# A change to a kernel

A Trainium2 kernel in raw Bass for eight cores. Each change is traced through the code before it is run; then its result is given, and at the end why.

## The inputs

From the reference program:

~~~python
kernel_name = 'mk_seq_postln_d1_jaxref_1024_d92851'
def setup_inputs(seed: int = 0):
    np.random.seed(seed)
    _w = jnp.asarray
    def _L0_attn_setup():
        import jax, jax.numpy as jnp
        import numpy as np
        import math
        D_MODEL = 1024
        N_HEADS = 16
        D_K = D_MODEL // N_HEADS
        MAX_REL = 32
        key = jax.random.key(seed)
        ks = jax.random.split(key, 8)
        B, S = (8, 1024)
        x = jax.random.normal(ks[0], (B, S, D_MODEL), dtype=jnp.float32)
        scale = 1.0 / math.sqrt(D_MODEL)
        Wq = jax.random.normal(ks[1], (D_MODEL, D_MODEL), dtype=jnp.float32) * scale
        Wk = jax.random.normal(ks[2], (D_MODEL, D_MODEL), dtype=jnp.float32) * scale
        Wv = jax.random.normal(ks[3], (D_MODEL, D_MODEL), dtype=jnp.float32) * scale
        Wo = jax.random.normal(ks[4], (D_MODEL, D_MODEL), dtype=jnp.float32) * scale
        b_o = jnp.zeros((D_MODEL,), dtype=jnp.float32)
        rel_k_emb = jax.random.normal(ks[5], (2 * MAX_REL + 1, D_K), dtype=jnp.float32) * 0.02
        rel_v_emb = jax.random.normal(ks[6], (2 * MAX_REL + 1, D_K), dtype=jnp.float32) * 0.02
        return {'x': x, 'Wq': Wq, 'Wk': Wk, 'Wv': Wv, 'Wo': Wo, 'b_o': b_o, 'rel_k_emb': rel_k_emb, 'rel_v_emb': rel_v_emb}
    _L0_attn_in = _L0_attn_setup()
    def _L0_ffn_setup():
        import jax, jax.numpy as jnp
        import numpy as np
        B, S, D_MODEL, D_HIDDEN = (4, 2048, 1024, 4096)
        def act_quant(x):
            scale = 127.0 / jnp.clip(jnp.max(jnp.abs(x), axis=-1, keepdims=True), 1e-05)
            return jnp.clip(jnp.round(x * scale), -128, 127) / scale
        def weight_quant(w):
            scale = 1.0 / jnp.clip(jnp.mean(jnp.abs(w)), 1e-05)
            return jnp.clip(jnp.round(w * scale), -1, 1) / scale
        def bit_linear(x, w):
            xq = x + jax.lax.stop_gradient(act_quant(x) - x)
            wq = w + jax.lax.stop_gradient(weight_quant(w) - w)
            return jnp.einsum('bsd,hd->bsh', xq, wq)
        def depthwise_conv1d(x_bcl, w, b):
            y = jax.lax.conv_general_dilated(x_bcl, w, window_strides=(1,), padding=[(1, 1)], dimension_numbers=('NCH', 'OIH', 'NCH'), feature_group_count=x_bcl.shape[1])
            return y + b[None, :, None]
        key = jax.random.key(seed)
        ks = jax.random.split(key, 5)
        lim1 = 1.0 / np.sqrt(D_MODEL)
        lim2 = 1.0 / np.sqrt(D_HIDDEN)
        limc = 1.0 / np.sqrt(3.0)
        return {'x': jax.random.normal(ks[0], (B, S, D_MODEL), dtype=jnp.float32), 'w1': jax.random.uniform(ks[1], (D_HIDDEN, D_MODEL), jnp.float32, -lim1, lim1), 'conv_w': jax.random.uniform(ks[2], (D_HIDDEN, 1, 3), jnp.float32, -limc, limc), 'conv_b': jax.random.uniform(ks[3], (D_HIDDEN,), jnp.float32, -limc, limc), 'w2': jax.random.uniform(ks[4], (D_MODEL, D_HIDDEN), jnp.float32, -lim2, lim2)}
    _L0_ffn_in = _L0_ffn_setup()
    _d = {
        "L0_attn_x": _L0_attn_in["x"],
        "L0_attn_Wq": _L0_attn_in["Wq"],
        "L0_attn_Wk": _L0_attn_in["Wk"],
        "L0_attn_Wv": _L0_attn_in["Wv"],
        "L0_attn_Wo": _L0_attn_in["Wo"],
        "L0_attn_b_o": _L0_attn_in["b_o"],
        "L0_attn_rel_k_emb": _L0_attn_in["rel_k_emb"],
        "L0_attn_rel_v_emb": _L0_attn_in["rel_v_emb"],
        "L0_ffn_w1": _L0_ffn_in["w1"],
        "L0_ffn_conv_w": _L0_ffn_in["conv_w"],
        "L0_ffn_conv_b": _L0_ffn_in["conv_b"],
        "L0_ffn_w2": _L0_ffn_in["w2"],
    }
    _x0 = _d["L0_attn_x"]
    _d["L0_attn_x"] = jax.random.normal(jax.random.fold_in(jax.random.key(seed), 1), (8, 2048, 1024), dtype=_x0.dtype)
    del _x0
    return _d
~~~

## The kernel

This version passes the check below. Parts that the changes do not touch are left out, as marked.

~~~python
import numpy as np
import concourse.bass as bass
import concourse.mybir as mybir
from contextlib import ExitStack
from concourse.bass_utils import run_bass_kernel_spmd
F32 = mybir.dt.float32
BF16 = mybir.dt.bfloat16
FP8 = mybir.dt.float8e4
AF = mybir.ActivationFunctionType
ALU = mybir.AluOpType
AX = mybir.AxisListType.X
RND_C = 1.5 * 2 ** 23
LOW = -3.0e38
S, D, H, DH = 2048, 1024, 16, 4096
NT, KC, HC = S // 128, D // 128, DH // 128
NPAIR = 32
LAG = 20
NSTEP = 16 * NPAIR + LAG
NPT = 6
WIN = 192
CW = WIN + 96
CPAD = 8 * CW + 96
LP = 320
USLOT = 4 * 128 * (LP + 1)
FSLOT = 8 * 128 * LP
SB_BYTES = 212832
ABS_AT = 24
WS_AT = 44
class Prog:
    def __init__(self):
        self.nc = bass.Bass("TRN2", target_bir_lowering=False)
        self._dram()
        self._sbuf()
        self._psum()
        self._count()
# ... lines 36 to 56 left out
    def _sbuf(self):
        nc = self.nc
        arena = nc.alloc_sbuf_tensor("arena", [128, SB_BYTES], mybir.dt.uint8)
        base = nc.lookup_mloc(arena).addr
        top = [base]
        def at(name, cols, dtype, alias=None, rows=128):
            n = (cols * mybir.dt.size(dtype) + 31) & ~31
            off = top[0] if alias is None else alias
            if alias is None:
                top[0] += n
            return nc.alloc_sbuf_tensor_at(name, [rows, cols], dtype, offset=off)
        o_kt, o_qt, o_vh, o_vl, o_a = (base + 32768 * i for i in range(5))
        o_w = o_a + 65536
        top[0] = o_w
        self.kt = at("kt", 8 * S, BF16, o_kt)
        self.qt = at("qt", 8 * S, BF16, o_qt)
# ... lines 73 to 78 left out
        K = 1024
        self.pt = at("pt", NPT * 1024, BF16, o_a)
        self.pw = at("pw", 8 * WIN, BF16, o_a + 12 * K)
        self.ut = at("ut", 2 * 1024, BF16, o_a + 15 * K)
        self.mrow = at("mrow", 2 * 512, BF16, o_a + 19 * K)
        self.mcol = at("mcol", 512, BF16, o_a + 21 * K)
        self.rec = at("rec", 512, F32, o_a + 22 * K)
        self.fbuf = at("fbuf", 2 * 8 * WIN, BF16, o_a + 53 * K)
        self.cb = [at("cb%d" % i, CPAD, BF16, o_a + o * K) for i, o in enumerate((24, 59, 48))]
        self.mx = at("mx", 2 * 48, F32, o_a + 29 * K)
        self.m8 = at("m8", 24, F32, o_a + 29 * K + 384)
        self.onesf = at("onesf", 128, F32, o_a + 29 * K + 512)
        self.xr = [at("xr%d" % i, D, F32, o_a + o * K) for i, o in enumerate((24, 0, 4))]
        self.bob = at("bob", D, F32, o_a + 28 * K)
# ... lines 93 to 111 left out
        self.ident = at("ident", 128, BF16)
        self.identf = at("identf", 128, F32)
        self.gk = at("gk", WIN, BF16)
        self.rvd = at("rvd", 128, BF16)
        self.dmix = at("dmix", 64, BF16)
        self.sel = [at("sel%d" % i, 128, BF16) for i in range(3)]
        self.selw = at("selw", WIN, BF16)
        self.onesb = at("onesb", 64, BF16)
        self.rv64 = at("rv64", 64, F32)
        self.rv0 = at("rv0", 64, F32)
# ... lines 122 to 125 left out
        self.st = at("st", 24, F32)
        self.q2 = at("q2", 20, F32)
        assert top[0] - base <= SB_BYTES, top[0] - base
    def _psum(self):
        nc = self.nc
        self.pss = [nc.alloc_psum_tensor("pss%d" % i, [128, 1024], F32) for i in range(3)]
        self.psc = nc.alloc_psum_tensor("psc", [128, 512], F32)
        self.psm = nc.alloc_psum_tensor("psm", [128, 512], F32)
    def bank(self, i):
        if i < 6:
            return self.pss[i // 2][:, (i % 2) * 512:(i % 2) * 512 + 512]
        return self.psc[:, :] if i == 6 else self.psm[:, :]
    def _count(self):
        self.ej, n = {}, 0
# ... lines 140 to 142 left out
        for T in range(NSTEP):
            a, s = divmod(T, 16)
            b, u = divmod(T - LAG, 16)
            if 0 <= b < NPAIR:
                self.ej["S", b, u] = n
                n += 2
            if a + 1 < NPAIR and s < 4:
                self.ej["F", a + 1, s] = n
                n += 1
            if 0 <= b < NPAIR and u < 4:
                self.ej["W", b, u] = n
                n += 1
# ... lines 155 to 157 left out
            if T == WS_AT + 2:
                self.ej["ws", 0, 0] = n
                n += 1
    def rbank(self, j):
        return self.bank(j % 3)
    def ebank(self, j):
        return self.bank(3 + j % 3)
    def window(self, t):
        return (32 if t == 0 else 0), (160 if t == NT - 1 else WIN)
    def kinds(self, g, u):
        r = u - 4 * g
        if r <= -2:
            return ((1, 0, 512),)
        if r >= 3:
            return ((0, 0, 512),)
        c = 128 * (r + 1)
        return tuple(k for k in ((0, 0, c), (2, c, c + 128), (1, c + 128, 512)) if k[1] < k[2])
# ... lines 175 to 191 left out
    def dve_consts(self, e):
# ... lines 193 to 201 left out
        e.memset(self.sel[2][:, 0:96], 1.0)
        e.memset(self.sel[2][:, 96:128], 0.0)
        e.memset(self.dmix[:, :], 0.0)
        e.memset(self.selw[:, :], 0.0)
        e.memset(self.sel[0][:, :], 0.0).then_inc(s["c_set"], 1)
        e.wait_ge(s["c_set"], 2)
        for r in (0, 64):
            e.memset(self.sel[2][r:r + 2, 96:128], 1.0)
            e.memset(self.sel[0][r:r + 2, :], 1.0)
            e.memset(self.selw[r:r + 2, :], 1.0)
        e.wait_ge(s["c_in"], 16 * 5)
        e.tensor_scalar(self.gk[:, 0:128], bass.AP(self.rkt, 0, [[65, 128], [0, 128]]),
                        self.rkt[:, 64:65], None, ALU.subtract)
# ... lines 215 to 218 left out
    def gp_consts(self, e):
        s = self.sem
        e.wait_ge(s["c_set"], 2)
        e.affine_select(self.ident[:, :], self.ident[:, :], [[-1, 128]],
                        ALU.is_equal, 0.0, base=0, channel_multiplier=1)
        e.affine_select(self.identf[:, :], self.identf[:, :], [[-1, 128]],
                        ALU.is_equal, 0.0, base=0, channel_multiplier=1).then_inc(s["c_ident"], 1)
    def gp_load(self, e):
        s = self.sem
        def weight(dst, src, sem):
            for i in range(4):
                e.dma_start(out=dst[:, i * 2048:(i + 1) * 2048],
                            in_=bass.AP(src, i * 256 * D, [[D, 128], [128 * D, 2], [1, D]])
                            ).then_inc(s[sem], 16)
        def columns(nb):
            for i in range(2):
                e.dma_start(out=bass.AP(self.xt, i * 4 * S + nb * 512, [[KC * S, 128], [S, 4], [1, 512]]),
                            in_=bass.AP(self.xt_in, i * 512 * S + nb * 512, [[S, 128], [128 * S, 4], [1, 512]])
                            ).then_inc(s["x_in%d" % nb], 16)
# ... lines 238 to 274 left out
    def on_act(self, i):
        return i < ABS_AT and i % 2 == 0
    def proj_free(self, e, i):
        if self.on_act(i):
            e.wait_ge(self.sem["proj_act"], i // 2 + 1)
        else:
            e.wait_ge(self.sem["proj_dve"], sum(1 for k in range(i + 1) if not self.on_act(k)))
    def proj_dst(self, i):
        t, nb, p = (self.kt if i < 32 else self.qt), (i % 32) // 8, i % 8
        return t[:, p * S + nb * 512: p * S + nb * 512 + 512]
    def act_proj(self, e):
        s = self.sem
        for i in range(0, ABS_AT, 2):
            e.wait_ge(s["proj_ps"], i + 1)
            e.activation(self.proj_dst(i), self.bank(i % 8), AF.Copy,
                         scale=1.0 if i < 32 else 0.125).then_inc(s["proj_act"], 1)
        for i in range(64):
            e.wait_ge(s["a_in%d" % (i % 3)], 16 * (i // 3 + 1))
            w = self.wst[:, i % 3 * 1024: i % 3 * 1024 + 1024]
            e.activation(w, w, AF.Abs, accum_out=self.wsum[:, i:i + 1]).then_inc(s["w_abs"], 1)
    def sp_abs(self, e):
        s = self.sem
        e.wait_ge(s["z_out"], 16 * 5)
        e.wait_ge(s["wq_in"], 64)
        for i in range(64):
            if i >= 3:
                e.wait_ge(s["w_abs"], i - 2)
            self.load_w(e, i, s["a_in%d" % (i % 3)])
    def load_w(self, e, i, sem):
        o = self.wst[:, i % 3 * 1024: i % 3 * 1024 + 1024]
        if i < 32:
            kc, c = i // 4, i % 4 * 1024
            e.dma_start(out=o, in_=self.w1_in[kc * 128:(kc + 1) * 128, c:c + 1024]).then_inc(sem, 16)
        else:
            hc = i - 32
            e.dma_start(out=o, in_=self.w2_in[hc * 128:(hc + 1) * 128, :]).then_inc(sem, 16)
    def dve_proj(self, e):
        s = self.sem
        for i in range(64):
# ... lines 314 to 319 left out
            e.tensor_scalar(self.proj_dst(i), self.bank(i % 8), 1.0 if i < 32 else 0.125, None,
                            ALU.mult).then_inc(s["proj_dve"], 1)
        for i in range(64, 96):
            tt, hf = (i - 64) // 2, i % 2
# ... lines 324 to 330 left out
    def q0(self, pr):
        return (pr % 8) * S + (pr // 8) * 512
    def pe_rel(self, e, pr, i):
        s = self.sem
        j = self.ej["F", pr, i]
        if j >= 3:
            e.wait_ge(s["e_done"], j - 2)
        hs = slice(i // 2 * 64, i // 2 * 64 + 64)
        for k in range(2):
            q = self.q0(pr) + (i % 2 * 2 + k) * 128
            m = e.matmul(self.ebank(j)[:, k * WIN:(k + 1) * WIN], self.qt[hs, q:q + 128], self.gk[hs, :],
                         start=(k == 0), stop=(k == 1))
        m.then_inc(s["e_ps"], 1)
    def pe_first(self, e, T):
        s = self.sem
        pr, st = divmod(T, 16)
        tl, c = divmod(st, 4)
        t = (pr // 8) * 4 + tl
        w0, w1 = self.window(t)
        base = 128 * t - 32
        a, b = max(base + w0, 512 * c), min(base + w1, 512 * c + 512)
        if st == 0:
            e.wait_ge(s["c_skew%d" % (pr % 3)], 32 * (pr // 3 + 1))
        last = [None, None]
        for hp in range(2):
            j = 2 * T + hp
            if j >= 3:
                e.wait_ge(s["mx"], j - 2)
            hs = slice(hp * 64, hp * 64 + 64)
            p = (pr % 8) * S
            last[hp] = e.matmul(self.rbank(j), self.qt[hs, p + t * 128: p + t * 128 + 128],
                                self.kt[hs, p + c * 512: p + c * 512 + 512], start=True, stop=a >= b)
        if a < b:
            for hp in range(2):
                cb = 96 + (hp * 4 + tl) * CW + a - base
                last[hp] = e.matmul(self.rbank(2 * T + hp)[:, a - 512 * c: b - 512 * c], self.ident[:, :],
                                    self.cb[pr % 3][:, cb: cb + b - a], start=False, stop=True)
        for hp in range(2):
            last[hp].then_inc(s["r_ps"], 1)
    def pe_second(self, e, pr, u):
        s = self.sem
        g, p = pr // 8, (pr % 8) * S
        j = self.ej["S", pr, u]
        q = self.q0(pr)
        last = [None, None]
        for hp in range(2):
            if j + hp >= 3:
                e.wait_ge(s["e_done"], j + hp - 2)
            hs = slice(hp * 64, hp * 64 + 64)
            e.matmul(self.ebank(j + hp), self.kt[hs, p + u * 128: p + u * 128 + 128],
                     self.qt[hs, q:q + 512], start=True, stop=False)
        for tl in range(4):
            d = u - 4 * g - tl
            if abs(d) > 1:
                continue
            for hp in range(2):
                cb = (hp * 4 + tl) * CW + 128 * (d + 1)
                e.matmul(self.ebank(j + hp)[:, tl * 128:tl * 128 + 128],
                         self.cb[pr % 3][:, cb:cb + 128], self.ident[:, :], start=False, stop=False)
        if u == 0:
            e.wait_ge(s["e_done"], self.ej["M", pr, 0] + 1)
        for kind, c0, c1 in self.kinds(g, u):
            for hp in range(2):
                r = slice(hp * 64, hp * 64 + 64)
                o = pr % 2 * 512
                last[hp] = e.matmul(self.ebank(j + hp)[:, c0:c1], self.sel[kind][r, :],
                                    self.mrow[r, o + c0:o + c1], start=False, stop=(c1 == 512))
        for hp in range(2):
            last[hp].then_inc(s["e_ps"], 1)
    def pe_window(self, e, pr, i):
        s = self.sem
        hp = i // 2
        j = self.ej["W", pr, i]
        hs = slice(hp * 64, hp * 64 + 64)
        e.wait_ge(s["e_done"], j - 2)
        for k in range(2):
            tl = i % 2 * 2 + k
            t = (pr // 8) * 4 + tl
            w0, w1 = self.window(t)
            o = self.ebank(j)[:, k * WIN + w0:k * WIN + w1]
            q, kb = self.q0(pr) + tl * 128, (pr % 8) * S + 128 * t - 32
            cb, mr = 96 + (hp * 4 + tl) * CW, pr % 2 * 512 + tl * 128
            e.matmul(o, self.qt[hs, q:q + 128], self.kt[hs, kb + w0:kb + w1], start=True, stop=False)
            e.matmul(o, self.ident[:, :], self.cb[pr % 3][:, cb + w0:cb + w1], start=False, stop=False)
            m = e.matmul(o, self.mrow[hs, mr:mr + 128], self.selw[hs, 0:w1 - w0], start=False, stop=True)
        m.then_inc(s["e_ps"], 1)
    def pe_mrow(self, e, pr):
        s = self.sem
        j = self.ej["M", pr, 0]
        e.wait_ge(s["e_done"], j - 2)
        e.wait_ge(s["m"], 7 * (pr + 1))
        for tl in range(4):
            m = e.matmul(self.ebank(j)[:, tl * 128:tl * 128 + 128], self.mcol[:, tl * 128:tl * 128 + 128],
                         self.ident[:, :], start=True, stop=True)
        m.then_inc(s["e_ps"], 1)
    def pe_av(self, e, pr, u):
        s = self.sem
        e.wait_ge(s["e_done"], self.ej["S", pr, u] + 2)
        if u == 0 and pr:
            e.wait_ge(s["nrm"], pr)
            e.wait_ge(s["ln"], 2 * pr - 1)
        vb, pb = u * D + (pr % 8) * 128, (16 * pr + u) % NPT * 1024
        for kind, c0, c1 in self.kinds(pr // 8, u):
# ... lines 434 to 440 left out
        for hp in range(2):
# ... lines 442 to 444 left out
    def pe_band(self, e, pr):
        s = self.sem
        for hp in range(2):
            e.wait_ge(s["ut%d" % hp], 32 * (pr + 1))
            for blk in range(2):
                ub = hp * 1024 + blk * 512
                m = e.matmul(self.psc[hp * 64:hp * 64 + 64, :], self.rvd[:, blk * 64:blk * 64 + 64],
                             self.ut[:, ub:ub + 512], start=False, stop=(blk == 1))
        m.then_inc(s["av"], 1)
    def pe_attention(self, e):
# ... lines 455 to 462 left out
        for T in range(NSTEP + 1):
            a, st = divmod(T, 16)
            b, u = divmod(T - LAG, 16)
            if 0 <= b < NPAIR:
                self.pe_second(e, b, u)
            if a < NPAIR:
                self.pe_first(e, T)
            if a + 1 < NPAIR and st < 4:
                self.pe_rel(e, a + 1, st)
            if 0 <= b < NPAIR and u < 4:
                self.pe_window(e, b, u)
            if 1 <= a <= NPAIR and st == 2:
                self.pe_mrow(e, a - 1)
            if T == WS_AT + 2:
                j = self.ej["ws", 0, 0]
                e.wait_ge(s["e_done"], j - 2)
                e.wait_ge(s["w_sc"], 1)
                e.matmul(self.ebank(j)[:, 0:2], self.onesf[:, :], self.sw[:, 6:8],
                         start=True, stop=True).then_inc(s["e_ps"], 1)
            if u == 0 and b >= 1:
                self.pe_av(e, b - 1, 15)
                self.pe_band(e, b - 1)
            if 0 <= b < NPAIR and u >= 2:
                if u == 2:
                    self.pe_av(e, b, 0)
                self.pe_av(e, b, u - 1)
    def act_rel(self, e, pr, i):
        s = self.sem
        j = self.ej["F", pr, i]
        e.wait_ge(s["e_ps"], j + 1)
        if pr >= 2 and i == 0:
            e.wait_ge(s["f_out"], 32 * (pr - 1))
        o = ((pr % 2) * 8 + 2 * i) * WIN
        e.activation(self.fbuf[:, o:o + 2 * WIN], self.ebank(j)[:, 0:2 * WIN], AF.Copy).then_inc(s["e_done"], 1)
    def act_exp(self, e, pr, u, hp):
        s = self.sem
        j, n = self.ej["S", pr, u] + hp, 16 * pr + u
        e.wait_ge(s["e_ps"], j + 1)
        if n >= NPT:
            e.wait_ge(s["avs"], n - NPT + 1)
        o = n % NPT * 1024 + hp * 512
        e.activation(self.pt[:, o:o + 512], self.ebank(j), AF.Exp).then_inc(s["e_done"], 1)
    def act_window(self, e, pr, i):
        s = self.sem
        j, hp = self.ej["W", pr, i], i // 2
        e.wait_ge(s["e_ps"], j + 1)
        if i % 2 == 0:
            e.wait_ge(s["u_out%d" % hp], 16 * pr)
        t = (pr // 8) * 4 + i % 2 * 2
        c0, c1 = self.window(t)[0], WIN + self.window(t + 1)[1]
        o = 2 * i * WIN
        e.activation(self.pw[:, o + c0:o + c1], self.ebank(j)[:, c0:c1], AF.Exp).then_inc(s["e_done"], 1)
    def act_mrow(self, e, pr):
        s = self.sem
        j = self.ej["M", pr, 0]
        e.wait_ge(s["e_ps"], j + 1)
        if pr >= 2:
            e.wait_ge(s["av"], pr - 1)
        o = pr % 2 * 512
        e.activation(self.mrow[:, o:o + 512], self.ebank(j), AF.Copy).then_inc(s["e_done"], 1)
    def act_ln(self, e, pr):
        s = self.sem
        e.wait_ge(s["avs"], 16 * pr + 16)
        if pr:
            e.wait_ge(s["nrm"], pr)
        e.activation(self.rec[:, :], self.psm[:, :], AF.Ln).then_inc(s["ln"], 1)
    def act_inv(self, e, pr):
        s = self.sem
        e.wait_ge(s["ln"], 2 * pr + 1)
        e.activation(self.rec[:, :], self.rec[:, :], AF.Exp, scale=-1.0).then_inc(s["ln"], 1)
    def act_attention(self, e):
        s = self.sem
# ... lines 535 to 537 left out
        for T in range(NSTEP + 2):
            a, st = divmod(T, 16)
            b, u = divmod(T - LAG, 16)
            if 0 <= b < NPAIR:
                self.act_exp(e, b, u, 0)
            if u == 1 and b >= 1:
                self.act_ln(e, b - 1)
            if 0 <= b < NPAIR:
                self.act_exp(e, b, u, 1)
            if u == 1 and b >= 1:
                self.act_inv(e, b - 1)
            if a + 1 < NPAIR and st < 4:
                self.act_rel(e, a + 1, st)
            if 0 <= b < NPAIR and u < 4:
                self.act_window(e, b, u)
            if 1 <= a <= NPAIR and st == 2:
                self.act_mrow(e, a - 1)
            if T == WS_AT + 2:
                j = self.ej["ws", 0, 0]
                e.wait_ge(s["e_ps"], j + 1)
                e.activation(self.sw[:, 8:10], self.ebank(j)[:, 0:2], AF.Copy).then_inc(s["e_done"], 1)
    def mxcol(self, pr, hp, tl, c):
        return ((pr % 2 * 2 + hp) * 4 + tl) * 6 + c
    def dve_max(self, e, T):
        s = self.sem
        pr, st = divmod(T, 16)
        tl, c = divmod(st, 4)
        g = pr // 8
        edge = 128 * (4 * g + tl) - 32
        for hp in range(2):
            j = 2 * T + hp
            b = self.rbank(j)
            o = self.mxcol(pr, hp, tl, 0)
            e.wait_ge(s["r_ps"], j + 1)
            k = min(max(edge - 512 * c, 0), 512)
            if k:
                r = e.reduce_max(self.mx[:, o + c:o + c + 1], b[:, 0:k], axis=AX)
            if k < 512:
                n = o + c + (2 if tl == 0 else 1) if k == 0 else o + g + 1
                r = e.reduce_max(self.mx[:, n:n + 1], b[:, k:512], axis=AX)
            r.then_inc(s["mx"], 1)
    def dve_rowmax(self, e, pr):
        s, g = self.sem, pr // 8
        k = 7 * pr
        far, near, m = (self.m8[:, 8 * i:8 * i + 8] for i in range(3))
        mx = self.mx[:, pr % 2 * 48:pr % 2 * 48 + 48].rearrange("p (t c) -> p t c", c=6)
        dl = bass.AP(self.cb[pr % 3], 96, [[CPAD, 128], [CW, 8]])
        def col(i):
            return bass.AP(self.mcol, i, [[512, 128], [64, 2], [128, 4]])
        e.wait_ge(s["mx"], 32 * (pr + 1))
        if pr:
            e.wait_ge(s["m"], 7 * pr)
        e.reduce_max(far, mx[:, :, 0:g + 1], axis=AX).then_inc(s["m"], 1)
        e.reduce_max(near, mx[:, :, g + 1:6], axis=AX).then_inc(s["m"], 1)
        e.wait_ge(s["m"], k + 1)
        e.tensor_add(far, far, dl).then_inc(s["m"], 1)
        if pr:
            e.wait_ge(s["e_ps"], self.ej["M", pr - 1, 0] + 1)
        e.tensor_copy(col(2), dl.rearrange("p (h t) -> p h t", t=4)).then_inc(s["m"], 1)
        e.wait_ge(s["m"], k + 3)
        e.tensor_max(m, far, near).then_inc(s["m"], 1)
        e.wait_ge(s["m"], k + 5)
        e.tensor_scalar(col(0), m.rearrange("p (h t) -> p h t", t=4), -1.0, None, ALU.mult).then_inc(s["m"], 1)
        e.wait_ge(s["m"], k + 6)
        e.scalar_tensor_tensor(col(1), m.rearrange("p (h t) -> p h t", t=4), -1.0, col(0), ALU.mult,
                               ALU.subtract).then_inc(s["m"], 1)
    def dve_normalise(self, e, pr):
        s = self.sem
        e.wait_ge(s["av"], pr + 1)
        e.wait_ge(s["ln"], 2 * pr + 2)
        q = self.q0(pr)
        e.tensor_mul(self.qt[:, q:q + 512], self.psc[:, :], self.rec[:, :]).then_inc(s["nrm"], 1)
    def dve_attention(self, e):
        s = self.sem
# ... lines 612 to 616 left out
        e.memset(self.mx[:, :], LOW)
        e.memset(self.pw[:, :], 0.0).then_inc(s["a_set"], 1)
        e.wait_ge(s["a_set"], 1)
        for T in range(NSTEP + 2):
            a, st = divmod(T, 16)
            b, u = divmod(T - LAG, 16)
            if a < NPAIR:
                if st == 0 and a in (16, 24):
                    g = a // 8
                    e.wait_ge(s["m"], 7 * a)
                    e.memset(bass.AP(self.mx, g, [[96, 128], [48, 2], [24, 2]]), LOW).then_inc(s["mlow"], 1)
                    e.wait_ge(s["mlow"], g - 1)
                if st == 0 and a >= 2:
                    e.wait_ge(s["m"], 7 * (a - 1))
                self.dve_max(e, T)
                if st == 15:
                    self.dve_rowmax(e, a)
# ... lines 634 to 646 left out
    def dve_wscale(self, e):
        s, sw = self.sem, self.sw
        e.wait_ge(s["e_done"], self.ej["ws", 0, 0] + 1)
        e.tensor_scalar(sw[:, 0:2], sw[:, 8:10], 1.0 / (D * DH), 1e-5, ALU.mult,
                        ALU.max).then_inc(s["w_sc"], 2)
        e.wait_ge(s["w_sc"], 3)
        e.reciprocal(sw[:, 2:4], sw[:, 0:2]).then_inc(s["w_sc"], 1)
        e.tensor_scalar(sw[:, 4:6], sw[:, 0:2], 1.0 / 127.0, None, ALU.mult).then_inc(s["w_sc"], 1)
    def gp_ternary(self, e):
        s = self.sem
# ... lines 657 to 660 left out
        for i in range(64):
# ... lines 662 to 665 left out
            e.wait_ge(s["w_in%d" % m], 16 * (i // 3 + 1))
            e.tensor_scalar(w, w, self.sw[:, c:c + 1], RND_C, ALU.mult, ALU.add).then_inc(s["w_tern"], 1)
            e.wait_ge(s["w_tern"], 3 * i + 1)
            e.tensor_scalar(w, w, RND_C, -1.0, ALU.subtract, ALU.max).then_inc(s["w_tern"], 1)
            e.wait_ge(s["w_tern"], 3 * i + 2)
            e.tensor_scalar(o, w, 1.0, None, ALU.min).then_inc(s["w_tern"], 1)
            e.wait_ge(s["w_tern"], 3 * i + 3)
            if i < 32:
# ... lines 674 to 681 left out
    def sp_rel_out(self, e, pr, hp):
        s = self.sem
        e.wait_ge(s["e_done"], self.ej["F", pr, 2 * hp + 1] + 1)
        if pr >= 2 and hp == 0:
            e.wait_ge(s["c_skew%d" % ((pr - 2) % 3)], 32 * ((pr - 2) // 3 + 1))
        par = pr % 2
        e.dma_start(out=bass.AP(self.f_d, par * FSLOT + hp * 4 * 128 * LP, [[LP, 128], [128 * LP, 4], [1, WIN]]),
                    in_=bass.AP(self.fbuf, (par * 8 + 4 * hp) * WIN, [[16 * WIN, 128], [WIN, 4], [1, WIN]])
                    ).then_inc(s["f_out"], 16)
    def sp_rel_back(self, e, pr):
        s, par = self.sem, pr % 2
        e.wait_ge(s["f_out"], 32 * (pr + 1))
        if pr >= 3:
            e.wait_ge(s["av"], pr - 2)
        for hp in range(2):
            e.dma_start(out=bass.AP(self.cb[pr % 3], 96 + 4 * hp * CW, [[CPAD, 128], [CW, 4], [1, WIN]]),
                        in_=bass.AP(self.f_d, par * FSLOT + hp * 4 * 128 * LP + 127,
                                    [[LP - 1, 128], [128 * LP, 4], [1, WIN]])).then_inc(s["c_skew%d" % (pr % 3)], 16)
    def sp_window(self, e, pr, hp):
        s, par = self.sem, pr % 2
        e.wait_ge(s["e_done"], self.ej["W", pr, 2 * hp + 1] + 1)
        if pr == 24 and hp == 0:
            e.wait_ge(s["a_set"], 2)
        if pr >= 2:
            e.wait_ge(s["ut%d" % hp], 32 * (pr - 1))
        e.dma_start(out=bass.AP(self.u_d, (par * 2 + hp) * USLOT + 127, [[LP, 128], [128 * (LP + 1), 4], [1, WIN]]),
                    in_=bass.AP(self.pw, hp * 4 * WIN, [[8 * WIN, 128], [WIN, 4], [1, WIN]])
                    ).then_inc(s["u_out%d" % hp], 16)
    def sp_band(self, e, pr, hp):
        s, par = self.sem, pr % 2
        e.wait_ge(s["u_out%d" % hp], 16 * (pr + 1))
        if pr:
            e.wait_ge(s["av"], pr)
        for blk in range(2):
            o = hp * 1024 + blk * 512
            e.dma_start(out=self.ut[:, o:o + 512],
                        in_=bass.AP(self.u_d, (par * 2 + hp) * USLOT + blk * 128, [[LP + 1, 512], [1, 128]]),
                        transpose=True).then_inc(s["ut%d" % hp], 16)
    def sp_attention(self, e):
        s = self.sem
        e.wait_ge(s["proj_dve"], 96 - ABS_AT // 2)
        e.wait_ge(s["a_set"], 1)
        for hp in range(2):
# ... lines 725 to 739 left out
    def gp_oproj(self, e):
        s = self.sem
        e.wait_ge(s["bo_in"], 16)
        for tt in range(NT):
            x = self.xr[tt % 3][:, :]
            e.wait_ge(s["xr_in%d" % (tt % 3)], 16 * (tt // 3 + 1))
            e.tensor_add(x, x, self.bob[:, :]).then_inc(s["xb"], 1)
    def sp_oproj(self, e):
        s = self.sem
        e.wait_ge(s["av"], NPAIR)
        e.dma_start(out=self.bob[:, :], in_=bass.AP(self.bo_in, 0, [[0, 128], [1, D]])).then_inc(s["bo_in"], 16)
        for tt in range(3):
# ... lines 752 to 756 left out
        e.dma_start(out=self.cbi[:, :], in_=self.cb_in[:, :]).then_inc(s["cwb_in"], 16)
        e.wait_ge(s["nrm"], NPAIR)
        for i in range(4):
            e.dma_start(out=self.w1q[:, i * 8192:(i + 1) * 8192],
                        in_=self.w1q_d[:, i * 8192:(i + 1) * 8192]).then_inc(s["w1q_in"], 16)
        for tt in range(NT):
# ... lines 763 to 766 left out
            e.dma_start(out=self.xqt[:, :].rearrange("p (k t) -> p k t", t=S)[:, :, tt * 128:(tt + 1) * 128],
                        in_=self.xq[:, tt % 2 * D: tt % 2 * D + D], transpose=True).then_inc(s["xqt%d" % (tt % 2)], 16)
            if tt + 3 < NT:
                e.wait_ge(s["x1_out%d" % (tt % 3)], 16 * (tt // 3 + 1))
                e.dma_start(out=self.xr[tt % 3][:, :],
                            in_=self.x_in[(tt + 3) * 128:(tt + 4) * 128, :]).then_inc(s["xr_in%d" % (tt % 3)], 16)
    def pe_oproj(self, e):
        s = self.sem
        e.wait_ge(s["wo_in"], 64)
        e.wait_ge(s["nrm"], NPAIR)
        for tt in range(NT):
            if tt >= 3:
# ... lines 779 to 786 left out
    def dve_norm1(self, e):
        s, st = self.sem, self.st
        for tt in range(NT):
# ... lines 790 to 803 left out
            e.wait_ge(s["n1"], k + 3)
            e.tensor_scalar(x, x, st[:, 12:13], st[:, 14:15], ALU.subtract, ALU.mult).then_inc(s["n1"], 1)
            e.wait_ge(s["n1"], k + 4)
            e.tensor_reduce(st[:, 15:16], x, axis=AX, op=ALU.max,
                            apply_absolute_value=True).then_inc(s["n1"], 1)
            e.wait_ge(s["n1"], k + 5)
            e.tensor_scalar(st[:, 16:17], st[:, 15:16], 1e-5, None, ALU.max).then_inc(s["n1"], 1)
# ... lines 811 to 821 left out
    def f1bank(self, f):
        return (self.pss[0][:, 0:512], self.pss[0][:, 512:1024], self.pss[1][:, 0:512])[f % 3]
    def f2bank(self, tl):
        return (self.pss[1][:, 512:1024], self.pss[2][:, 0:512], self.pss[2][:, 512:1024], self.psc[:, :])[tl]
    def sp_w2(self, e, q):
        s = self.sem
        if q >= 3:
            e.wait_ge(s["f2"], q - 2)
        c = q % 8 * 4096
        e.dma_start(out=self.w2s[:, q % 3 * 4096: q % 3 * 4096 + 4096],
                    in_=self.w2q_d[:, c:c + 4096]).then_inc(s["w2_in%d" % (q % 3)], 16)
# ... lines 833 to 855 left out
        for tl in range(4):
            e.wait_ge(s["out%d" % tl], 64)
    def pe_f1(self, e, f):
        s = self.sem
        b, hc = f // HC, f % HC
        if f >= 3:
            e.wait_ge(s["cv"], 2 * (f - 2))
        for kc in range(KC):
            m = e.matmul(self.f1bank(f), self.w1q[:, kc * DH + hc * 128: kc * DH + hc * 128 + 128],
                         self.xqt[:, kc * S + b * 512: kc * S + b * 512 + 512],
                         start=(kc == 0), stop=(kc == KC - 1))
        m.then_inc(s["f1"], 1)
# ... lines 868 to 889 left out
        for tl in range(4):
# ... lines 891 to 894 left out
        for tl in range(4):
# ... lines 896 to 919 left out
    def act_ident(self, e, f):
        s = self.sem
        b, hc = f // HC, f % HC
        e.wait_ge(s["f1"], f + 1)
        if b:
            e.wait_ge(s["q"], HC * (b - 1) + hc // 2 * 2 + 2)
        e.activation(self.h2[:, hc * 512:(hc + 1) * 512], self.f1bank(f), AF.Identity,
                     bias=self.cbi[:, hc:hc + 1], scale=self.cw[:, HC + hc:HC + hc + 1]).then_inc(s["id"], 1)
    def act_silu(self, e, b, j):
        s = self.sem
        e.wait_ge(s["hl"], 8 * b + j + 1)
        h = self.h2[:, j * 2048:(j + 1) * 2048]
        e.activation(h, h, AF.Silu).then_inc(s["si"], 1)
# ... lines 933 to 945 left out
    def act_sd2(self, e, b):
        s = self.sem
        e.wait_ge(s["n2"], 13 * b + 8)
        e.activation(self.n2s[:, 8:12], bass.AP(self.n2s, 1, [[16, 128], [2, 4]]), AF.Sqrt,
                     bias=self.epsc[:, :]).then_inc(s["sd2"], 1)
    def act_norm1(self, e):
        s = self.sem
        for tt in range(NT):
            e.wait_ge(s["n1"], 9 * tt + 2)
            e.activation(self.st[:, 20:21], self.st[:, 13:14], AF.Sqrt,
                         bias=self.epsc[:, :]).then_inc(s["sd1"], 1)
# ... lines 957 to 1017 left out
        for st in range(2):
# ... lines 1019 to 1029 left out
    def dve_out(self, e, b, hf):
        s = self.sem
        e.wait_ge(s["f2"], 8 * b + 4 * hf + 4)
        for tl in range(4):
            if hf == 0:
                e.wait_ge(s["y_in%d" % tl], 16 * (b + 1))
            y = self.y[:, tl * D + hf * 512: tl * D + hf * 512 + 512]
            e.scalar_tensor_tensor(y, self.f2bank(tl), self.a2[b % 2][:, tl:tl + 1], y, ALU.mult,
                                   ALU.add).then_inc(s["ev"], 1)
    def dve_stats2(self, e, b):
        s, st, n2 = self.sem, self.st, self.n2s
        e.wait_ge(s["ev"], 8 * b + 8)
        for tl in range(4):
            y = self.y[:, tl * D:(tl + 1) * D]
            if tl:
                e.wait_ge(s["n2"], 13 * b + 2 * tl)
            e.bn_stats(st[:, 0:6], y[:, 0:512])
            e.bn_stats(st[:, 6:12], y[:, 512:1024]).then_inc(s["n2"], 1)
            e.wait_ge(s["n2"], 13 * b + 2 * tl + 1)
            e.bn_aggr(n2[:, 2 * tl:2 * tl + 2],
                      st[:, 0:12].rearrange("p (a c) -> p a c", c=6)).then_inc(s["n2"], 1)
    def dve_norm2(self, e, b):
        s, n2 = self.sem, self.n2s
        e.wait_ge(s["sd2"], b + 1)
        e.reciprocal(n2[:, 12:16], n2[:, 8:12]).then_inc(s["n2"], 1)
        e.wait_ge(s["n2"], 13 * b + 9)
        for tl in range(4):
            y = self.y[:, tl * D:(tl + 1) * D]
            e.tensor_scalar(y, y, n2[:, 2 * tl:2 * tl + 1], n2[:, 12 + tl:13 + tl], ALU.subtract,
                            ALU.mult).then_inc(s["n2"], 1)
# ... lines 1060 to 1090 left out
    SEMS = """c_in c_set c_ready c_ident z_out a_set wk_in wq_in wv_in wo_in x_in0 x_in1 x_in2 x_in3
# ... lines 1092 to 1096 left out
    def build(self):
        nc = self.nc
        self.a2 = [self.q2[:, 12:16], self.q2[:, 16:20]]
        with ExitStack() as ctx:
            self.sem = {n: ctx.enter_context(nc.semaphore("s_" + n)) for n in self.SEMS}
            block = ctx.enter_context(nc.Block())
            @block.tensor
            def _(e):
                self.pe_proj(e)
                self.pe_attention(e)
                self.pe_oproj(e)
                self.pe_ffn(e)
            @block.scalar
            def _(e):
                self.act_proj(e)
                self.act_attention(e)
                self.act_norm1(e)
                self.act_ffn(e)
            @block.vector
            def _(e):
                self.dve_consts(e)
                self.dve_proj(e)
                self.dve_attention(e)
                self.dve_norm1(e)
                self.dve_ffn(e)
            @block.sync
            def _(e):
                self.sp_consts(e)
                self.sp_abs(e)
                self.sp_attention(e)
                self.sp_oproj(e)
                self.sp_ffn(e)
            @block.gpsimd
            def _(e):
                self.gp_load(e)
                self.gp_ternary(e)
                self.gp_oproj(e)
        return nc
_PROG_CACHE = {}
def get_nc():
    if "nc" not in _PROG_CACHE:
        _PROG_CACHE["nc"] = Prog().build()
    return _PROG_CACHE["nc"]
# ... lines 1140 to 1168 left out
~~~

## The check

Each version is built for the chip and then run in the instruction-level simulator with its race detector on. The run must end, and the outputs must be finite and agree with the reference within bounds. A version can fail by a data race, a semaphore race, a deadlock, NaN or inf, wrong values, a read of memory that it has not written, or a refusal by the build. The simulator fills memory that was never written with NaN and refuses most reads of bytes that still belong to an earlier tile. The race detector takes semaphore waits and drains, with what follows from them, as order. Queue order serves between TensorE's matmuls and transposes, except in the row-tile case below; on another engine it does not order a compute instruction's write after an earlier compute instruction's read, whatever the distance. It also counts as data races, when nothing orders them, two engines on one PSUM bank and 32-partition quadrant, reads included; two matmuls from different row tiles of one tiling mode into one bank and quadrant; and two Pool instructions in which different Q7 cores both read or both write the same 16 partitions, the cores being counted from each operand's start partition. A wait on an engine's compute instruction covers its earlier compute instructions. Most reads of SBUF or PSUM bytes last written under another tensor's name are refused, padding included.

## Change 1, to the kernel above

~~~diff
--- before.py
+++ after.py
@@ -86,7 +86,7 @@
         self.fbuf = at("fbuf", 2 * 8 * WIN, BF16, o_a + 53 * K)
         self.cb = [at("cb%d" % i, CPAD, BF16, o_a + o * K) for i, o in enumerate((24, 59, 48))]
         self.mx = at("mx", 2 * 48, F32, o_a + 29 * K)
-        self.m8 = at("m8", 24, F32, o_a + 29 * K + 384)
+        self.m8 = at("m8", 32, F32, o_a + 29 * K + 384)
         self.onesf = at("onesf", 128, F32, o_a + 29 * K + 512)
         self.xr = [at("xr%d" % i, D, F32, o_a + o * K) for i, o in enumerate((24, 0, 4))]
         self.bob = at("bob", D, F32, o_a + 28 * K)
@@ -115,7 +115,6 @@
         self.rvd = at("rvd", 128, BF16)
         self.dmix = at("dmix", 64, BF16)
         self.sel = [at("sel%d" % i, 128, BF16) for i in range(3)]
-        self.selw = at("selw", WIN, BF16)
         self.onesb = at("onesb", 64, BF16)
         self.rv64 = at("rv64", 64, F32)
         self.rv0 = at("rv0", 64, F32)
@@ -202,13 +201,11 @@
         e.memset(self.sel[2][:, 0:96], 1.0)
         e.memset(self.sel[2][:, 96:128], 0.0)
         e.memset(self.dmix[:, :], 0.0)
-        e.memset(self.selw[:, :], 0.0)
         e.memset(self.sel[0][:, :], 0.0).then_inc(s["c_set"], 1)
         e.wait_ge(s["c_set"], 2)
         for r in (0, 64):
             e.memset(self.sel[2][r:r + 2, 96:128], 1.0)
             e.memset(self.sel[0][r:r + 2, :], 1.0)
-            e.memset(self.selw[r:r + 2, :], 1.0)
         e.wait_ge(s["c_in"], 16 * 5)
         e.tensor_scalar(self.gk[:, 0:128], bass.AP(self.rkt, 0, [[65, 128], [0, 128]]),
                         self.rkt[:, 64:65], None, ALU.subtract)
@@ -341,62 +338,76 @@
             m = e.matmul(self.ebank(j)[:, k * WIN:(k + 1) * WIN], self.qt[hs, q:q + 128], self.gk[hs, :],
                          start=(k == 0), stop=(k == 1))
         m.then_inc(s["e_ps"], 1)
-    def pe_first(self, e, T):
-        s = self.sem
+    def band_part(self, T):
         pr, st = divmod(T, 16)
         tl, c = divmod(st, 4)
         t = (pr // 8) * 4 + tl
         w0, w1 = self.window(t)
-        base = 128 * t - 32
-        a, b = max(base + w0, 512 * c), min(base + w1, 512 * c + 512)
-        if st == 0:
-            e.wait_ge(s["c_skew%d" % (pr % 3)], 32 * (pr // 3 + 1))
-        last = [None, None]
+        return max(128 * t - 32 + w0, 512 * c), min(128 * t - 32 + w1, 512 * c + 512)
+    def pe_first(self, e, T):
+        s = self.sem
+        pr, st = divmod(T, 16)
+        tl, c = divmod(st, 4)
+        t = (pr // 8) * 4 + tl
+        a, b = self.band_part(T)
         for hp in range(2):
             j = 2 * T + hp
             if j >= 3:
                 e.wait_ge(s["mx"], j - 2)
             hs = slice(hp * 64, hp * 64 + 64)
             p = (pr % 8) * S
-            last[hp] = e.matmul(self.rbank(j), self.qt[hs, p + t * 128: p + t * 128 + 128],
-                                self.kt[hs, p + c * 512: p + c * 512 + 512], start=True, stop=a >= b)
-        if a < b:
-            for hp in range(2):
-                cb = 96 + (hp * 4 + tl) * CW + a - base
-                last[hp] = e.matmul(self.rbank(2 * T + hp)[:, a - 512 * c: b - 512 * c], self.ident[:, :],
-                                    self.cb[pr % 3][:, cb: cb + b - a], start=False, stop=True)
+            m = e.matmul(self.rbank(j), self.qt[hs, p + t * 128: p + t * 128 + 128],
+                         self.kt[hs, p + c * 512: p + c * 512 + 512], start=True, stop=a >= b)
+            if a >= b:
+                m.then_inc(s["r_ps"], 1)
+    def pe_first_band(self, e, T):
+        s = self.sem
+        pr, st = divmod(T, 16)
+        tl, c = divmod(st, 4)
+        a, b = self.band_part(T)
+        if a >= b:
+            return
+        base = 128 * ((pr // 8) * 4 + tl) - 32
+        e.wait_ge(s["c_skew%d" % (pr % 3)], 32 * (pr // 3 + 1))
         for hp in range(2):
-            last[hp].then_inc(s["r_ps"], 1)
+            cb = 96 + (hp * 4 + tl) * CW + a - base
+            e.matmul(self.rbank(2 * T + hp)[:, a - 512 * c: b - 512 * c], self.ident[:, :],
+                     self.cb[pr % 3][:, cb: cb + b - a], start=False, stop=True).then_inc(s["r_ps"], 1)
+    def near(self, pr, u):
+        return [tl for tl in range(4) if abs(u - (pr // 8) * 4 - tl) <= 1]
     def pe_second(self, e, pr, u):
         s = self.sem
         g, p = pr // 8, (pr % 8) * S
         j = self.ej["S", pr, u]
         q = self.q0(pr)
-        last = [None, None]
+        near = self.near(pr, u)
         for hp in range(2):
             if j + hp >= 3:
                 e.wait_ge(s["e_done"], j + hp - 2)
             hs = slice(hp * 64, hp * 64 + 64)
             e.matmul(self.ebank(j + hp), self.kt[hs, p + u * 128: p + u * 128 + 128],
                      self.qt[hs, q:q + 512], start=True, stop=False)
-        for tl in range(4):
-            d = u - 4 * g - tl
-            if abs(d) > 1:
-                continue
-            for hp in range(2):
-                cb = (hp * 4 + tl) * CW + 128 * (d + 1)
-                e.matmul(self.ebank(j + hp)[:, tl * 128:tl * 128 + 128],
-                         self.cb[pr % 3][:, cb:cb + 128], self.ident[:, :], start=False, stop=False)
         if u == 0:
             e.wait_ge(s["e_done"], self.ej["M", pr, 0] + 1)
         for kind, c0, c1 in self.kinds(g, u):
             for hp in range(2):
                 r = slice(hp * 64, hp * 64 + 64)
                 o = pr % 2 * 512
-                last[hp] = e.matmul(self.ebank(j + hp)[:, c0:c1], self.sel[kind][r, :],
-                                    self.mrow[r, o + c0:o + c1], start=False, stop=(c1 == 512))
+                m = e.matmul(self.ebank(j + hp)[:, c0:c1], self.sel[kind][r, :],
+                             self.mrow[r, o + c0:o + c1], start=False, stop=(not near and c1 == 512))
+                if not near and c1 == 512:
+                    m.then_inc(s["e_ps"], 1)
+    def pe_second_band(self, e, pr, u):
+        s = self.sem
+        j = self.ej["S", pr, u]
+        near = self.near(pr, u)
         for hp in range(2):
-            last[hp].then_inc(s["e_ps"], 1)
+            for tl in near:
+                cb = (hp * 4 + tl) * CW + 128 * (u - (pr // 8) * 4 - tl + 1)
+                m = e.matmul(self.ebank(j + hp)[:, tl * 128:tl * 128 + 128],
+                             self.cb[pr % 3][:, cb:cb + 128], self.ident[:, :], start=False, stop=(tl == near[-1]))
+            if near:
+                m.then_inc(s["e_ps"], 1)
     def pe_window(self, e, pr, i):
         s = self.sem
         hp = i // 2
@@ -407,18 +418,28 @@
             tl = i % 2 * 2 + k
             t = (pr // 8) * 4 + tl
             w0, w1 = self.window(t)
-            o = self.ebank(j)[:, k * WIN + w0:k * WIN + w1]
             q, kb = self.q0(pr) + tl * 128, (pr % 8) * S + 128 * t - 32
-            cb, mr = 96 + (hp * 4 + tl) * CW, pr % 2 * 512 + tl * 128
-            e.matmul(o, self.qt[hs, q:q + 128], self.kt[hs, kb + w0:kb + w1], start=True, stop=False)
-            e.matmul(o, self.ident[:, :], self.cb[pr % 3][:, cb + w0:cb + w1], start=False, stop=False)
-            m = e.matmul(o, self.mrow[hs, mr:mr + 128], self.selw[hs, 0:w1 - w0], start=False, stop=True)
+            e.matmul(self.ebank(j)[:, k * WIN + w0:k * WIN + w1], self.qt[hs, q:q + 128],
+                     self.kt[hs, kb + w0:kb + w1], start=(k == 0), stop=False)
+    def pe_window_band(self, e, pr, i):
+        s = self.sem
+        j = self.ej["W", pr, i]
+        w = [self.window((pr // 8) * 4 + i % 2 * 2 + k) for k in range(2)]
+        if w[0] == w[1]:
+            m = e.matmul(self.ebank(j)[:, 0:2 * WIN].rearrange("p (a c) -> p a c", c=WIN), self.ident[:, :],
+                         bass.AP(self.cb[pr % 3], 96 + 2 * i * CW, [[CPAD, 128], [CW, 2], [1, WIN]]),
+                         start=False, stop=True)
+        else:
+            for k in range(2):
+                cb = 96 + (2 * i + k) * CW
+                m = e.matmul(self.ebank(j)[:, k * WIN + w[k][0]:k * WIN + w[k][1]], self.ident[:, :],
+                             self.cb[pr % 3][:, cb + w[k][0]:cb + w[k][1]], start=False, stop=(k == 1))
         m.then_inc(s["e_ps"], 1)
     def pe_mrow(self, e, pr):
         s = self.sem
         j = self.ej["M", pr, 0]
         e.wait_ge(s["e_done"], j - 2)
-        e.wait_ge(s["m"], 7 * (pr + 1))
+        e.wait_ge(s["m"], 8 * (pr + 1))
         for tl in range(4):
             m = e.matmul(self.ebank(j)[:, tl * 128:tl * 128 + 128], self.mcol[:, tl * 128:tl * 128 + 128],
                          self.ident[:, :], start=True, stop=True)
@@ -471,6 +492,12 @@
                 self.pe_rel(e, a + 1, st)
             if 0 <= b < NPAIR and u < 4:
                 self.pe_window(e, b, u)
+            if 0 <= b < NPAIR:
+                self.pe_second_band(e, b, u)
+            if a < NPAIR:
+                self.pe_first_band(e, T)
+            if 0 <= b < NPAIR and u < 4:
+                self.pe_window_band(e, b, u)
             if 1 <= a <= NPAIR and st == 2:
                 self.pe_mrow(e, a - 1)
             if T == WS_AT + 2:
@@ -508,10 +535,12 @@
         e.wait_ge(s["e_ps"], j + 1)
         if i % 2 == 0:
             e.wait_ge(s["u_out%d" % hp], 16 * pr)
-        t = (pr // 8) * 4 + i % 2 * 2
-        c0, c1 = self.window(t)[0], WIN + self.window(t + 1)[1]
-        o = 2 * i * WIN
-        e.activation(self.pw[:, o + c0:o + c1], self.ebank(j)[:, c0:c1], AF.Exp).then_inc(s["e_done"], 1)
+        for k in range(2):
+            n = 2 * i + k
+            w0, w1 = self.window((pr // 8) * 4 + n % 4)
+            a = e.activation(self.pw[:, n * WIN + w0:n * WIN + w1], self.ebank(j)[:, k * WIN + w0:k * WIN + w1],
+                             AF.Exp, bias=self.m8[:, 24 + n:25 + n])
+        a.then_inc(s["e_done"], 1)
     def act_mrow(self, e, pr):
         s = self.sem
         j = self.ej["M", pr, 0]
@@ -578,15 +607,15 @@
             r.then_inc(s["mx"], 1)
     def dve_rowmax(self, e, pr):
         s, g = self.sem, pr // 8
-        k = 7 * pr
-        far, near, m = (self.m8[:, 8 * i:8 * i + 8] for i in range(3))
+        k = 8 * pr
+        far, near, m, neg = (self.m8[:, 8 * i:8 * i + 8] for i in range(4))
         mx = self.mx[:, pr % 2 * 48:pr % 2 * 48 + 48].rearrange("p (t c) -> p t c", c=6)
         dl = bass.AP(self.cb[pr % 3], 96, [[CPAD, 128], [CW, 8]])
         def col(i):
             return bass.AP(self.mcol, i, [[512, 128], [64, 2], [128, 4]])
         e.wait_ge(s["mx"], 32 * (pr + 1))
         if pr:
-            e.wait_ge(s["m"], 7 * pr)
+            e.wait_ge(s["m"], 8 * pr)
         e.reduce_max(far, mx[:, :, 0:g + 1], axis=AX).then_inc(s["m"], 1)
         e.reduce_max(near, mx[:, :, g + 1:6], axis=AX).then_inc(s["m"], 1)
         e.wait_ge(s["m"], k + 1)
@@ -597,10 +626,12 @@
         e.wait_ge(s["m"], k + 3)
         e.tensor_max(m, far, near).then_inc(s["m"], 1)
         e.wait_ge(s["m"], k + 5)
+        if pr:
+            e.wait_ge(s["e_done"], self.ej["W", pr - 1, 3] + 1)
+        e.tensor_scalar(neg, m, -1.0, None, ALU.mult).then_inc(s["m"], 1)
         e.tensor_scalar(col(0), m.rearrange("p (h t) -> p h t", t=4), -1.0, None, ALU.mult).then_inc(s["m"], 1)
-        e.wait_ge(s["m"], k + 6)
-        e.scalar_tensor_tensor(col(1), m.rearrange("p (h t) -> p h t", t=4), -1.0, col(0), ALU.mult,
-                               ALU.subtract).then_inc(s["m"], 1)
+        e.wait_ge(s["m"], k + 7)
+        e.tensor_sub(col(1), neg.rearrange("p (h t) -> p h t", t=4), col(0)).then_inc(s["m"], 1)
     def dve_normalise(self, e, pr):
         s = self.sem
         e.wait_ge(s["av"], pr + 1)
@@ -623,11 +654,11 @@
             if a < NPAIR:
                 if st == 0 and a in (16, 24):
                     g = a // 8
-                    e.wait_ge(s["m"], 7 * a)
+                    e.wait_ge(s["m"], 8 * a)
                     e.memset(bass.AP(self.mx, g, [[96, 128], [48, 2], [24, 2]]), LOW).then_inc(s["mlow"], 1)
                     e.wait_ge(s["mlow"], g - 1)
                 if st == 0 and a >= 2:
-                    e.wait_ge(s["m"], 7 * (a - 1))
+                    e.wait_ge(s["m"], 8 * (a - 1))
                 self.dve_max(e, T)
                 if st == 15:
                     self.dve_rowmax(e, a)
~~~

### Trace

Step 1. The hunks in order.
- `m8` grows from 24 to 32 F32 columns.
- `selw` loses its allocation and its two memsets.
- `pe_first` splits into `pe_first` and `pe_first_band`; rbanks 0–2, `r_ps`, `mx`, and the `c_skew` wait moves.
- `pe_second` splits; its band part, with the `e_ps` increments wherever `near` is non-empty, moves to `pe_second_band`; ebanks 3–5.
- `pe_window` splits; it drops the `mrow`/`selw` term and uses `start=(k == 0)`. `pe_window_band` increments `e_ps`.
- `pe_mrow` waits on `m` for 8 per pair.
- `pe_attention` calls the three band methods after `pe_window`.
- `act_window` makes two activations with a bias from `m8[:, 24 + n]`.
- `dve_rowmax` gains `neg` and an `e_done` wait, at eight `m` increments per pair; two waits in `dve_attention` follow.

Step 2. Space for `m8`. It starts at o_a + 29K + 384 and now takes 128 bytes, ending at 29K + 512, where `onesf` starts. `mx` is 96 × 4 = 384 bytes and ends where `m8` starts. No overlap.

Step 3. `selw`. Its printed reader, in `pe_window`, is gone. The `c_set` increment sits on the `sel[0]` memset, which stays. Some lines of `dve_consts` are left out.

Step 4. Does the `m` arithmetic hold? Increments in `dve_rowmax`: far 1, near 2, add 3, copy 4, max 5, neg 6, col(0) 7, col(1) 8. `wait_ge(s["m"], k + 5)` precedes the reads of `m`, and `k + 7` covers neg and col(0) before `tensor_sub`. The printed waits use 8. Any wait on `m` in left-out lines is not visible.

Step 5. Is `neg` ordered with ACT? For pair pr it is written at T = 16pr + 15. PE waits `m` ≥ 8(pr + 1) in `pe_mrow` at T = 16pr + 18, then issues W at T = 16pr + 20, and ACT waits for W's `e_ps`. The read follows the write. The next overwrite waits for `self.ej["W", pr - 1, 3] + 1`, reached at T = 16pr + 7. PE's work there waits on DVE only for earlier `mx` values, and no cycle appears in the printed lines. Column 24 + n with n = 2i + k equals hp·4 + tl, the layout of `m`; an F32 [128, 1] bias is an ordinary ScalarE operand.

Step 6. Does `start=(k == 0)` in `pe_window` give the right accumulation? By the Trainium skill's PSUM page, the first matmul clears the bits of the whole bank on the quadrants it writes. k = 1 then lands on disjoint columns with clear bits and overwrites; the band adds on top. Both groups write all 128 partitions. Sound.

Step 7. `r_ps` order. At one T, either both hp increment in `pe_first` or both in `pe_first_band`, and both come before T + 1. `r_ps` has no other printed source, so `r_ps` ≥ j + 1 still means bank j is complete. Each pair has bands, so PE's `c_skew` wait reaches DVE through `r_ps` before `dl` is read at st = 15. This closes.

Step 8. `e_ps` order. ACT's waits use indices from `_count`: at one T, S takes n and n + 1, then F, then W. Do PE's increments still come in that order? F needs st < 4; since T − 20 = 16b + u, that gives u = 12..15. W needs u < 4, hence st = 4..7. F and W therefore never share a T.
- First trip, b = 0, g = 0: `near` is non-empty for u = 0..4, where F is absent. At u = 0..3 the order is S band, then W band, as counted. At u = 12, `near` is empty, so `pe_second` increments before `pe_rel`. Good.
- g = 1: tiles 4..7, near for u = 3..8. F is absent there as well.
- g = 2, b = 16, u = 12: `abs(u - (pr // 8) * 4 - tl) <= 1` gives |12 − 8 − 3| = 1 for tl = 3, so `near` is [3]. T = 256 + 12 + 20 = 288, so a = 18 and st = 0; a + 1 = 19 < 32, so `pe_rel(e, 19, 0)` runs.

Step 9. PE at T = 288. `pe_second(16, 12)` issues the S matmuls and the `sel` matmuls; `if not near and c1 == 512` is false, so `e_ps` stays at n. `pe_first` does not touch `e_ps`. `pe_rel` waits for `e_done` ≥ n (its j is n + 2) and ends in `m.then_inc(s["e_ps"], 1)`, taking `e_ps` to n + 1. Only afterwards does `pe_second_band` write `ebank(n)` columns 384..511 and increment to n + 2, then do the same for `ebank(n + 1)`, reaching n + 3.

Step 10. ACT at T = 288. `act_exp(16, 12, 0)` does `e.wait_ge(s["e_ps"], j + 1)` with j = n. F's increment meets it. ACT then reads all 512 columns of `ebank(n)`. Does its other wait protect that read? `wait_ge(s["avs"], n - NPT + 1)`, with its own local n = 268, concerns earlier AV work and says nothing about this band matmul. Nothing makes PE hold the band write until ACT has read, nor ACT hold its read until the band has been written. `act_exp(..., 1)` waits for n + 2, which hp 0's band meets while hp 1's band is still to come. Both are a TensorE write against a ScalarE read in one bank and quadrant; the PSUM page calls exactly that a collision.

Step 11. How often? Also b = 17..23 at u = 12, and b = 24..28 at u = 12..15, where g = 3 has near tiles and a + 1 = b + 3 < 32. The increments all come from PE in queue order, so the semaphore itself is not racy; the data accesses are.

Step 12. Remaining places. M at st = 2 waits for `e_done` ≥ j − 2, that is S hp 0 done; it is issued after `pe_second_band`, so no deadlock. The weight-scale slot at T = 46 has no F beside it.

Step 13. Weighing. The swapped `e_ps` order leaves an unordered PE write and ACT read in one PSUM bank, first at T = 288, whatever the timing. Scores without the band term could also give wrong values, but the race detector should meet the pair first. The forecast is a data race.

Verdict before the run: it fails with a data race (chance of passing: 3 in 100).

### Result

The version failed with a data race.

~~~text
PsumBankConflict: PSUM bank conflict (core 0): Activation READ(pss2) and the earlier PE WRITE(pss2) both use PSUM bank 5, partitions 0-31, and nothing orders them: the earlier instruction is PE instruction #5084 and engine Activation is only synchronized with PE instructions through #5083.
Prior Instruction I-7029 :  PE Matmult out=[dt.float32@pss2_set+896:[[1024, 128], [1, 128]]] in=[dt.bfloat16@ident_87_set:[[128, 128], [1, 128]], dt.bfloat16@cb1_59_set+1120:[[2400, 128], [1, 128]]] start_tensor_calc=False stop_tensor_calc=True tile_size=(128, 128) tile_position=(0, 0)  update:S[s_e_ps]++1
Current Instruction I-17391 : ACT Activation out=[dt.bfloat16@pt_51_set+4096:[[6144, 128], [1, 512]]] in=[dt.float32@pss2_set+512:[[1024, 128], [1, 512]], 0, 1, 0] func=ActivationFunctionType.Exp  update:S[s_e_done]++1
~~~

## Trying a fix

Steps 9 and 10 found it: PE #5084 is hp 0's band write into `ebank(n)` (pair 16, u = 12, tile 3, `cb1` column 1120, `pss2` column 896); Activation, reading from 512, is synchronized through #5083 only. `pe_rel` must increment `e_ps` after `pe_second_band`, as `_count` numbers them.

~~~diff
--- before.py
+++ after.py
@@ -489,10 +489,10 @@
             if a < NPAIR:
                 self.pe_first(e, T)
-            if a + 1 < NPAIR and st < 4:
-                self.pe_rel(e, a + 1, st)
             if 0 <= b < NPAIR and u < 4:
                 self.pe_window(e, b, u)
             if 0 <= b < NPAIR:
                 self.pe_second_band(e, b, u)
+            if a + 1 < NPAIR and st < 4:
+                self.pe_rel(e, a + 1, st)
             if a < NPAIR:
                 self.pe_first_band(e, T)
~~~

With `pe_rel` after `pe_second_band`, `e_ps` rises as S hp 0, S hp 1, F at every T, with M still later; W keeps its place after S. `pe_rel` waits for `e_done` of n only, which the S bands do not hold up, and its bank differs from both S banks, so no deadlock follows. What remains is a second fault behind the first, likeliest a left-out wait on `m` or use of `selw`. Chance of passing: 88 in 100.

The patched version passed the check.

The run confirms that `pe_rel` behind `pe_second_band` clears the message and that no second fault shows under the check; it was not run on a chip. The patch cures the fault. It gives up the relative-key matmuls between the S matmuls and their bands; directly behind `pe_first_band` would keep the same order of increments (not run). The forecast's second fault, in left-out uses of `m` or `selw`, was a guess, and none appeared.

## Why change 1 failed

The rule comes from the code: one count tells events apart only if the increments follow the numbering that the waits use. `_count` numbers S before F. Before the change, `pe_second` made both S increments itself, ahead of `pe_rel`, and that protected ACT's reads.

A chip could be harmed: the PSUM page gives a TensorE write at the same time as a ScalarE read in one bank and quadrant as `PSUM_COLLISION`, with mostly wrong data for the reader (not run).

The trace in hindsight. The forecast was right, and for the right cause. Steps 8 to 10 decided it. One step is too broad: step 12 takes M's wait to mean that S hp 0 is done, but at T = 18 (M of pair 0) the step holds no S at all. At T = 498 and 514 there is S but no F, so with M numbered right after S its wait is met before S hp 0 is done. The lines that number M are left out. This does not touch the verdict.

Step 11's further pairs (b = 17..23, and b = 24..28 at u = 12..15) recount correctly, but the message names only the pair at T = 288. Steps 3 and 4 left unseen lines of `dve_consts` and other waits on `m` open; the patched version, which keeps those hunks, settles them for the check. The same holds for step 5, which rules out a cycle through `neg` only for the printed lines. Step 12's claim of no deadlock is not settled for the failing order, since the patch moves `pe_rel`. The wrong values that step 13 allows for share this cause, so the patch removes them too.

To carry over. When the last matmul of a group, and with it the increment, moves later in a queue whose semaphore is counted by precomputed index, recheck the issue order against that numbering at every step where two event kinds meet, including later pairs where a condition such as `near` first becomes non-empty.
